# A change to a kernel

A Trainium2 kernel in raw Bass. Each change is traced through the code before it is run; then its result is given, and at the end why.

## The inputs

From the reference program:

~~~python
kernel_name = 'mk_gnn_resnorm_d4_gnn_r8_24d7ff'
~~~

The reference program's inputs, by name, type and shape:

~~~text
x: float32 [512, 512]
src: int32 [16384]
dst: int32 [16384]
edge_attr_4: float32 [16384, 4]
edge_attr_8: float32 [16384, 8]
L0_gnn_W: float32 [8, 64, 512]
L0_gnn_a: float32 [8, 128]
L1_gnn_Wq: float32 [512, 2048]
L1_gnn_bq: float32 [2048]
L1_gnn_Wk: float32 [512, 2048]
L1_gnn_bk: float32 [2048]
L1_gnn_Wv: float32 [512, 2048]
L1_gnn_bv: float32 [2048]
L1_gnn_Wskip: float32 [512, 2048]
L1_gnn_bskip: float32 [2048]
L1_gnn_Wlin: float32 [2048, 512]
L1_gnn_blin: float32 [512]
L1_gnn_gamma: float32 [512]
L1_gnn_beta: float32 [512]
L2_gnn_W_up0: float32 [128, 128]
L2_gnn_W_up1: float32 [128, 128]
L2_gnn_W_mlp1: float32 [8, 64]
L2_gnn_W_mlp2: float32 [64, 64]
L2_gnn_W_mlp3: float32 [64, 64]
L2_gnn_W_mlp4: float32 [64, 512]
L2_gnn_W_out0: float32 [256, 128]
L2_gnn_W_out1: float32 [256, 128]
L3_gnn_W1: float32 [512, 1024]
L3_gnn_att_src1: float32 [4, 256]
L3_gnn_att_dst1: float32 [4, 256]
L3_gnn_b1: float32 [1024]
L3_gnn_W2: float32 [1024, 1024]
L3_gnn_att_src2: float32 [4, 256]
L3_gnn_att_dst2: float32 [4, 256]
L3_gnn_b2: float32 [1024]
L3_gnn_fcW: float32 [1024, 512]
L3_gnn_fcb: float32 [512]
~~~

## The kernel

This version passes the check below. Parts that the changes do not touch are left out, as marked.

~~~python
from contextlib import ExitStack
import concourse.bass as bass
from concourse import mybir
F32 = mybir.dt.float32
F32R = mybir.dt.float32r
BF16 = mybir.dt.bfloat16
F16 = mybir.dt.float16
I32 = mybir.dt.int32
U32 = mybir.dt.uint32
ALU = mybir.AluOpType
ACT = mybir.ActivationFunctionType
AX = mybir.AxisListType
P = 128
N = 512
D = 512
E = 16384
NB = N // P
KB = D // P
ET = E // P
# ... lines 20 to 28 stand in the diff
EPS = 1e-5
H0, F0 = 8, 64
H1 = 4
H3, F3 = 4, 256
W3 = H3 * F3
MUL = 128
HID = 64
SILU_2MOM = 1.679177
GROUP = 8
SPLIT_PASSES = ((0, 0), (0, 1), (1, 0))
class Steps:
    def __init__(self, eng, sem, turn=0, per_turn=0):
        self.eng, self.sem, self.base, self.n, self.per_turn = eng, sem, turn * per_turn, 0, per_turn
    def link(self, instruction):
        self.mark(instruction)
        self.wait()
    def mark(self, instruction):
        instruction.then_inc(self.sem, 1)
        self.n += 1
    def wait(self):
        self.eng.wait_ge(self.sem, self.base + self.n)
    def done(self):
        assert self.n == self.per_turn, self.n
def graph_kernel(nc, x, src, dst, ea, ef, w0, a0, wq, bq, wk, bk, wv, bv, wskip, bskip, wlin, blin, gamma, beta,
# ... lines 53 to 55 left out
    with ctx:
        def sem(name):
            return ctx.enter_context(nc.semaphore(name))
        def sb(name, shape, dt=F32, where=ctx):
            return where.enter_context(nc.sbuf_tensor(name, shape, dt))
        ps = [ctx.enter_context(nc.psum_tensor(f"bank{b}", [P, 512], F32)) for b in range(8)]
        records = nc.dram_tensor("records", [NU * UNIT, REC], F32)
        xup_dram = nc.dram_tensor("xup_dram", [N, 4 * MUL], F32)
        ident = sb("ident", [P, P])
        ones = sb("ones", [P, P])
        iota = sb("iota", [P, N])
        xs = sb("xs", [P, NB, D])
        xT = sb("xT", [P, KB, N])
        count = sb("count", [P, NB, N])
        nomask = sb("nomask", [P, NB, N])
        ln_stat = sb("ln_stat", [P, NB, 6])
# ... lines 72 to 78 stand in the diff
        gamma_b = sb("gamma_b", [P, D])
        s_xbeta, s_xlast, s_h1v = sem("s_xbeta"), sem("s_xlast"), sem("s_h1v")
        s_gate_dve, s_gate_pool, s_gate_sp = sem("s_gate_dve"), sem("s_gate_pool"), sem("s_gate_sp")
        def psum4(b):
            return ps[b][:, :].rearrange("p (c n) -> p c n", c=4)
        def variances(dve, s, s_var):
# ... lines 85 to 88 left out
            dve.tensor_scalar(ln_std[:, :], ln_mv[:, :, 1], EPS, None, ALU.add).then_inc(s_var, 1)
# ... lines 90 to 94 left out
        def layernorm(dve, s, s_var, s_std, src_t, dst_t, s_done):
# ... lines 96 to 98 left out
            for c in range(NB):
                dve.tensor_scalar(dst_t[:, c, :], src_t[:, c, :], ln_mv[:, c, 0:1], ln_r[:, c:c + 1],
                                  ALU.subtract, ALU.mult).then_inc(s_done, 1)
        lay1 = ExitStack()
        wA, wB, wC = ([sb(f"w{n}{part}", [P, KB, D], F32R, lay1) for part in ("_hi", "_lo")] for n in "ABC")
# ... lines 104 to 107 left out
        s_bTp, s_bT = sem("s_bTp"), sem("s_bT")
# ... lines 109 to 120 left out
        def split_weights(pool, i, job, high_done=False):
            half, turn = job % 2, i * (3 - job % 2) + job // 2
            w = split_buffer(job)
            pool.wait_ge(s_stage[half], turn * 16 + 16)
            pool.sem_inc(s_gate_pool, 1)
            if not high_done:
                pool.tensor_scalar(w[0][:, :, :], stage[:, half, :, :], 1.0, 1.0, ALU.mult, ALU.mult).then_inc(s_wh, 1)
# ... lines 128 to 131 left out
        with ExitStack() as c0:
            def t0(name, shape, dt=F32):
                return sb(name, shape, dt, c0)
            iota_i = t0("iota_i", [P, N], I32)
            iota_h = t0("iota_h", [P, N], F16)
            tri = t0("tri", [P, P])
            fill = t0("fill", [P, NU * UNIT // P, REC])
            dst_i, src_i, tmp_i = (t0(n, [P, ET], I32) for n in ("dst_i", "src_i", "tmp_i"))
            dst_f, src_f, blk_f, loc_f, pos_f = (t0(n, [P, ET]) for n in ("dst_f", "src_f", "blk_f", "loc_f", "pos_f"))
            pos_i = t0("pos_i", [P, ET], I32)
# ... lines 142 to 148 stand in the diff
            zero_b = t0("zero_b", [P, N], BF16)
            ohd = t0("ohd", [P, 4, N], BF16)
            ohs = t0("ohs", [P, 4, N], BF16)
            w0_sb = t0("w0_sb", [P, KB, D])
            w0T = t0("w0T", [P, KB, D])
# ... lines 154 to 157 left out
            maskT = w0_sb
            diag = t0("diag", [P, NB, P])
            tsum = t0("tsum", [P, 2, N])
            esc = t0("esc", [P, 2, N])
            lsc = t0("lsc", [P, 2, N])
# ... lines 163 to 169 stand in the diff
            exT = w0T[:, 2:4, :].rearrange("p b (g n) -> p b g n", g=NB)
            y0 = fill[:, :, :].rearrange("p r k -> p (r k)")[:, 0:NB * D].rearrange("p (c d) -> p c d", c=NB)
            s_idx, s_att, s_x, s_w0, s_a0, s_fill = (sem(n) for n in ("s_idx", "s_att", "s_x", "s_w0", "s_a0", "s_fill"))
            s_const, s_ident, s_iota, s_tot, s_off = (sem(n) for n in ("s_const", "s_ident", "s_iota", "s_tot", "s_off"))
            s_loc, s_pos, s_rec = (sem(n) for n in ("s_loc", "s_pos", "s_rec"))
            s_sent = [sem(f"s_sent{b}") for b in range(2)]
            s_fillset, s_oh, s_ohfree, s_cnt, s_cs, s_sij, s_efhi = (
                sem(n) for n in ("s_fillset", "s_oh", "s_ohfree", "s_cnt", "s_cs", "s_sij", "s_efhi"))
            s_t0, s_t0c, s_xh, s_xhc, s_zero = (sem(n) for n in ("s_t0", "s_t0c", "s_xh", "s_xhc", "s_zero"))
            s_mT, s_mTc = sem("s_mT"), sem("s_mTc")
            s_v0, s_diag, s_sjb, s_ts, s_em, s_ex = (sem(n) for n in ("s_v0", "s_diag", "s_sjb", "s_ts", "s_em", "s_ex"))
            s_nm, s_xT, s_xTc, s_o, s_y, s_lm, s_ri = (sem(n) for n in ("s_nm", "s_xT", "s_xTc", "s_o", "s_y", "s_lm", "s_ri"))
            s_ln0, s_ln0r, s_lnx0, s_xT0, s_xT0c = (sem(n) for n in ("s_ln0", "s_ln0r", "s_lnx0", "s_xT0", "s_xT0c"))
            with nc.Block() as block:
                @block.sync
                def _(sp):
# ... lines 186 to 196 left out
                    sp.dma_start(records.ap().rearrange("(p r) k -> p r k", p=P), fill[:, :, :]).then_inc(s_fill, 16)
# ... lines 198 to 207 left out
                def _(pool):
                    pool.iota(iota_i[:, :], pattern=[[1, N]], base=0, channel_multiplier=0).then_inc(s_iota, 1)
                    pool.memset(ones[:, :], 1.0).then_inc(s_const, 1)
                    pool.memset(ident[:, :], 0.0).then_inc(s_const, 1)
# ... lines 212 to 221 left out
                    pool.tensor_copy(rec[:, :, R_SRC].bitcast(I32), src_i[:, :]).then_inc(s_rec, 1)
                    pool.wait_ge(s_att, 32)
                    pool.tensor_copy(rec[:, :, R_Y:R_SRC], ea_sb[:, :, :]).then_inc(s_rec, 1)
# ... lines 225 to 227 left out
                    pool.tensor_tensor(rec[:, :, R_LO:R_Y], ef_sb[:, :, :], rec[:, :, R_EF:R_LO], ALU.subtract).then_inc(s_rec, 1)
# ... lines 229 to 231 left out
                    def send(tile):
                        group = tile // GROUP
                        b, turn = group % 2, group // 2
# ... lines 235 to 245 left out
                def _(pe):
# ... lines 247 to 262 left out
                    for c in range(NB):
                        pe.matmul(ps[4 + c][:, :], zero_b[:, 0:P], zero_b[:, :], start=True, stop=False,
                                  skip_group_check=True)
# ... lines 266 to 285 left out
                    for c in range(NB):
                        mm = pe.matmul(ps[4 + c][:, :], zero_b[:, 0:P], zero_b[:, :], start=False, stop=True,
                                       skip_group_check=True)
# ... lines 289 to 294 left out
                    def turn(h, c):
# ... lines 296 to 339 left out
                def _(act):
# ... lines 341 to 353 left out
                    for c in range(NB):
                        act.wait_ge(s_xh, c + 1)
                        act.activation(xh[:, c, :], ps[c % 2][:, :], ACT.Copy).then_inc(s_xhc, 1)
                    act.wait_ge(s_stage[0], 32)
                    act.activation(split_buffer(2)[0][:, :, :], stage[:, 0, :, :], ACT.Copy).then_inc(s_wh, 1)
                    act.wait_ge(s_cnt, 1)
                    for c in range(2):
                        act.activation(count[:, c, :], ps[4 + c][:, :], ACT.Copy).then_inc(s_cs, 1)
                    def tsum_step(h, c):
                        act.wait_ge(s_sjb, h + 1)
                        act.wait_ge(s_em, h * 4 + c + 1)
                        act.activation(tsum[:, c % 2, :], ps[0][:, :], ACT.Identity,
                                       bias=sij[:, 1, c, bass.ds(h, 1)]).then_inc(s_ts, 1)
# ... lines 367 to 370 left out
                    def evac_step(h, c):
                        act.wait_ge(s_xT, h * 4 + c + 1)
                        act.wait_ge(s_o, h * 4 + c + 1)
                        act.activation(exT[:, c % 2, :, :].rearrange("p g n -> p (g n)"), ps[2 + c % 2][:, :],
                                       ACT.Copy).then_inc(s_xTc, 1)
# ... lines 376 to 394 left out
                    act.activation(bT[:, :, :].rearrange("p a b -> p (a b)"), ps[6][:, 0:48], ACT.Copy).then_inc(s_bT, 1)
                    root(act, s_ln0, s_ln0r)
                @block.vector
                def _(dve):
# ... lines 399 to 412 left out
                    s.link(dve.tensor_tensor(mask_g[:, :, :], blk_f[:, None, :].to_broadcast([P, NG, ET]),
                                             iota[:, 0:NG, None].to_broadcast([P, NG, ET]), ALU.is_equal))
                    for g in range(NG):
                        s.mark(dve.tensor_tensor_scan(scan_g[:, g, :], ones[:, :], mask_g[:, g, :], 0.0,
                                                      ALU.mult, ALU.add))
# ... lines 418 to 437 stand in the diff
                        dve.wait_ge(s_ohfree, tile + 1)
                        dve.tensor_scalar(ohd[:, k, :], iota_h[:, :], dst_f[:, bass.ds(tile, 1)], None, ALU.is_equal)
                        dve.tensor_scalar(ohs[:, k, :], iota_h[:, :], src_f[:, bass.ds(tile, 1)], None,
                                          ALU.is_equal).then_inc(s_oh, 1)
                    with dve.Fori(0, ET // 16 + 1) as i:
# ... lines 443 to 458 left out
                    with dve.Fori(0, NB) as c:
                        for k in range(ET // 8):
                            one_hots(c * (ET // 8) + (ET // 2 + k), k % 4)
                            if k % 4 == 3:
                                step = k // 4
# ... lines 464 to 477 left out
                    dve.tensor_tensor(diag[:, :, :], ident[:, None, :].to_broadcast([P, NB, P]),
                                      sij[:, 0, :, 0:1].to_broadcast([P, NB, P]), ALU.mult).then_inc(s_diag, 1)
# ... lines 480 to 489 left out
                    def diagonal(h):
                        dve.wait_ge(s_ts, h * 4 + 1)
                        dve.tensor_tensor(diag[:, :, :], ident[:, None, :].to_broadcast([P, NB, P]),
                                          sij[:, 0, :, bass.ds(h, 1)].to_broadcast([P, NB, P]), ALU.mult).then_inc(s_diag, 1)
                    def score(h, c):
                        dve.wait_ge(s_ts, h * 4 + c + 5)
                        dve.sem_inc(s_gate_dve, 1)
                        dve.tensor_tensor_reduce(esc[:, c % 2, :], tsum[:, c % 2, :], maskT[:, c, :], 1.0, -3.0e38,
                                                 ALU.mult, ALU.max, emx[:, c % 2:c % 2 + 1]).then_inc(s_em, 1)
# ... lines 499 to 517 left out
                    def head(h, first=False, last=False):
                        for c in range(NB):
                            ahead = (h, c + 1) if c < NB - 1 else (h + 1, 0)
# ... lines 521 to 544 left out
        with ExitStack() as c1:
# ... lines 546 to 567 left out
            with nc.Block() as block:
# ... lines 569 to 597 left out
                def _(pe):
# ... lines 599 to 607 left out
                    def product(bank, left, lcols, right, start=True, stop=True, wait_last=None):
                        for k in range(KB):
                            if k == KB - 1 and wait_last:
                                wait_last()
                            for n, (a, b) in enumerate(SPLIT_PASSES):
                                mm = pe.matmul(bank, left[a][:, k, lcols], right[b][:, k, :],
                                               start=(start and k == 0 and n == 0),
                                               stop=(stop and k == KB - 1 and n == len(SPLIT_PASSES) - 1),
                                               skip_group_check=True)
# ... lines 617 to 703 left out
                def _(dve):
# ... lines 705 to 715 left out
                    with dve.Fori(0, H1) as i:
# ... lines 717 to 726 left out
                        def score(c):
# ... lines 728 to 730 left out
                            dve.tensor_tensor_reduce(sm1[:, c % 2, :], ps[4 + c][:, :], nomask[:, c, :], 1.0, -3.0e38,
                                                     ALU.add, ALU.max, mx1[:, c:c + 1]).then_inc(s_free, 1)
                            dve.wait_ge(s_free, i * GROUPS + GS + c + 5)
                            dve.tensor_scalar(nm1[:, c:c + 1], mx1[:, c:c + 1], -SCALE1, None, ALU.mult).then_inc(s_nm1, 1)
# ... lines 735 to 753 left out
                        def v_low(c):
                            dve.wait_ge(s_hi, i * 20 + HV + c + 1)
                            dve.tensor_tensor(q_or_v[1][:, c, :], vt1[:, c % 2, :], q_or_v[0][:, c, :].bitcast(F32),
                                              ALU.subtract).then_inc(s_vlo, 1)
                        for c in range(NB):
# ... lines 759 to 763 left out
                            dve.tensor_tensor(vt1[:, c % 2, :], ps[4 + c][:, :], bvb[:, bass.ds(h, 1), :].rearrange("p a c -> p (a c)"),
                                              ALU.add).then_inc(s_vt, 1)
# ... lines 766 to 769 left out
                        for c in range(NB):
                            dve.wait_ge(s_hi, i * 20 + HT + c + 1)
                            dve.tensor_tensor(k_or_p[1][:, :, c * P:(c + 1) * P], psum4(4 + c),
                                              k_or_p[0][:, :, c * P:(c + 1) * P].bitcast(F32), ALU.subtract).then_inc(s_free, 1)
# ... lines 774 to 785 left out
        b3row = sb("b3row", [W3 // P, 2, P], F32, lay3)
        s_w3 = [sem(f"s_w3_{n}") for n in range(3)]
        s_b3 = sem("s_b3")
        with ExitStack() as c2:
            def t2(name, shape, dt=F32):
# ... lines 791 to 814 stand in the diff
            upper = t2("upper", [P, 1])
# ... lines 816 to 822 stand in the diff
            sg = shared[:, 0:PT * 4 * MUL].rearrange("p (i d) -> p i d", i=PT)
            mT = shared[:, 0:8 * N].rearrange("p (c h n) -> p c h n", c=4, h=2)
            mT4 = shared[:, 8 * N:9 * N]
            y2 = acc[:, 0:NB * D].rearrange("p (c d) -> p c d", c=NB)
            s_w2, s_uT, s_uTc, s_up, s_upc, s_xup = (sem(n) for n in ("s_w2", "s_uT", "s_uTc", "s_up", "s_upc", "s_xup"))
            s_rl = [sem(f"s_rl{b}") for b in range(2)]
            s_ra = [sem(f"s_ra{b}") for b in range(2)]
            s_sg = [sem(f"s_sg{i}") for i in range(PT)]
            s_h3, s_oh2, s_ohy = (sem(n) for n in ("s_h3", "s_oh2", "s_ohy"))
            s_m, s_mc, s_w, s_msg, s_sc, s_fl, s_d2 = (sem(n) for n in ("s_m", "s_mc", "s_w", "s_msg", "s_sc", "s_fl", "s_d2"))
            s_mT2, s_mT2a, s_mT2v, s_o2 = (sem(n) for n in ("s_mT2", "s_mT2a", "s_mT2v", "s_o2"))
            s_x2, s_x3in, s_wm, s_upd, s_upper, s_lows = (
# ... lines 835 to 859 stand in the diff
                        sp.dma_start(wmB[rows, rows], wm2).then_inc(s_wm, 16)
                        for half in range(2):
                            sp.dma_start(wmC[rows, u, half * HID:(half + 1) * HID], wm3).then_inc(s_wm, 16)
                    load_input(1, 1)
                    sp.dma_start(wup[:, 0, :], wup0).then_inc(s_w2, 16)
# ... lines 865 to 869 left out
                    def loads(p, b):
                        sp.wait_ge(s_m, (p - 2) * STEPS + 1)
                        sp.sem_inc(s_gate_sp, 1)
                        load_input(p, b)
                        sp.wait_ge(s_sc, (p - 2) * PT + PT + 2)
                        sp.sem_inc(s_gate_sp, 1)
                        load_records(p, b)
# ... lines 877 to 887 left out
                    LOADS = PAIRS // 2 - 1
                    assert LOADS >= W3 // P >= KB and PAIRS == 2 * (LOADS + 1)
                    with sp.Fori(0, KB) as j:
                        loads(j * 2 + 2, 0)
                        weights3(w31_sb, w31, j, s_w3[0])
                        loads(j * 2 + 3, 1)
                        weights3(w32_sb, w32, j, s_w3[1])
                        weights3(fcw_sb, fcw, j, s_w3[2])
                    with sp.Fori(KB, W3 // P) as j:
                        loads(j * 2 + 2, 0)
# ... lines 898 to 906 stand in the diff
                        if i == 0:
                            pool.wait_ge(s_rl[b], turn * 32 + 32)
                            pool.sem_inc(s_gate_pool, 1)
                        u, k = divmod(i, UT)
                        pool.indirect_dma_start(sg[:, i, :], None, xup_dram.ap()[:, :],
                                                bass.IndirectOffsetOnAxis(ap=rb[:, b, u, k, R_SRC:R_SRC + 1].bitcast(I32), axis=0))\
                            .then_inc(s_sg[i], 16)
                    def low_h3(p, b, u):
                        pool.wait_ge(s_mc, p * COPIES + (5, 7)[u])
                        pool.tensor_tensor(h3[:, b, u, :], hC[:, :], h3[:, b, u, :].bitcast(F32), ALU.subtract)\
                            .then_inc(s_h3, 1)
                    def pair(p, turn, b):
                        for i in range(PT):
                            pool.wait_ge(s_msg, p * PT + i + 1)
                            pool.sem_inc(s_gate_pool, 1)
                            gather(turn, 1 - b, i)
                            if i == 5:
                                low_h3(p + 1, 1 - b, 0)
                            if i == 7:
                                low_h3(p + 1, 1 - b, 1)
# ... lines 927 to 938 stand in the diff
                    pool.wait_ge(s_xup, 16 * NB)
                    for i in range(PT):
                        gather(0, 0, i)
                    pair(0, 0, 0)
                    with pool.Fori(0, PAIRS // 2 - 1) as j:
                        pair(j * 2 + 1, j + 1, 1)
                        pair(j * 2 + 2, j + 1, 0)
                    for i in range(PT):
                        pool.wait_ge(s_sg[i], 16 * PAIRS)
                def turn_features(pe):
                    for c in range(NB):
                        pe.wait_ge(s_x2, c + 1)
                        for m in range(4):
                            part = xs[:, c, 0:MUL] if m == 0 else xs[:, c, MUL + m - 1:D:3]
# ... lines 953 to 963 left out
                def _(pe):
                    def edge_mlp(p, turn, b, step):
                        if step == 0:
                            pe.wait_ge(s_ra[b], turn * 64 + 64)
                            if not isinstance(turn, int) or p > 0:
# ... lines 969 to 1021 stand in the diff
                    turn_features(pe)
                    edge_mlp(0, 0, 0, 2)
                    up_features(pe)
# ... lines 1025 to 1039 stand in the diff
                        for j in range(4 if n < 8 else NG):
                            if n < 8:
                                c, g = n // 2, (n % 2) * 4 + j
                                mm = pe.transpose(ps[4 + n % 4][:, j * P:(j + 1) * P],
                                                  acc[:, g * ACC_W + c * MUL:g * ACC_W + (c + 1) * MUL], ident[:, :])
                            else:
# ... lines 1046 to 1050 left out
                    for c in range(NB):
                        nodes = slice(c * P, (c + 1) * P)
                        for m in range(4):
# ... lines 1054 to 1057 left out
                            for n, (t, half) in enumerate(terms):
                                mm = pe.matmul(ps[c][:, m * MUL:(m + 1) * MUL], t, wout[:, min(m, 1), half, :],
                                               start=(n == 0), stop=(n == len(terms) - 1))
                        mm.then_inc(s_o2, 1)
                @block.scalar
# ... lines 1063 to 1073 stand in the diff
                        else:
                            u = step - 3
                            if u or not isinstance(p, int) or p > 0:
                                act.wait_ge(s_h3, p * 2 + u)
                            act.activation(hC[:, :], src_ps[:, :], ACT.Silu, scale=SILU_2MOM * HID ** -0.5).then_inc(s_mc, 1)
                            act.wait_ge(s_mc, p * COPIES + (4, 6)[u])
                            act.activation(h3[:, b, u, :], hC[:, :], ACT.Copy, scale=upper[:, :]).then_inc(s_mc, 1)
                    def rows(p, b, i):
# ... lines 1082 to 1084 left out
                        if not isinstance(p, int) or p * PT + i >= OHB:
                            act.wait_ge(s_sc, p * PT + i - OHB + 1 + 2)
                        for m in range(4):
                            ins = act.activation(ohy[:, i % OHB, m, :], oh[:, u, k, :], ACT.Copy,
                                                 scale=rb[:, b, u, k, R_Y + m:R_Y + m + 1])
                        ins.then_inc(s_ohy, 1)
                    def pair(p, b, more=True):
                        for i in range(PT):
                            if i + 2 < PT:
                                rows(p, b, i + 2)
                            elif more:
                                rows(p + 1, 1 - b, i + 2 - PT)
# ... lines 1097 to 1103 stand in the diff
                    act.wait_ge(s_uT, 1)
                    for m in (0, 1):
                        act.activation(uT[:, m, :], ps[m][:, :], ACT.Copy).then_inc(s_uTc, 1)
                    edge_mlp(0, 0, 2)
                    for c in (0, 2):
                        act.wait_ge(s_up, c + 1)
                        act.activation(xup[:, c, :], ps[c][:, :], ACT.Copy, scale=MUL ** -0.5).then_inc(s_upc, 1)
# ... lines 1111 to 1119 left out
                    for n in range(0, 9, 2):
# ... lines 1121 to 1124 left out
                                .then_inc(s_mT2a, 1)
                        else:
                            act.activation(mT4, ps[4 + n % 4][:, :], ACT.Copy).then_inc(s_mT2a, 1)
                    root(act, s_ln2, s_ln2r)
                @block.vector
# ... lines 1130 to 1137 stand in the diff
                    for c in range(NB):
                        s.mark(dve.scalar_tensor_tensor(h1[:, c, :], ps[c][:, :], ln_mv[:, c, 0:1], gamma_b[:, :],
                                                        ALU.subtract, ALU.mult))
                    dve.wait_ge(s_ln1ar, 1)
                    s.link(dve.reciprocal(ln_r[:, :], ln_std[:, :]))
# ... lines 1143 to 1157 left out
                    dve.tensor_tensor(wm4_s[1][:, :], wm4_sb[:, :], wm4_s[0][:, :].bitcast(F32), ALU.subtract).then_inc(s_w4, 1)
# ... lines 1159 to 1161 left out
                    for c in (1, 3):
                        dve.wait_ge(s_up, c + 1)
                        dve.tensor_scalar(xup[:, c, :], ps[c][:, :], MUL ** -0.5, None, ALU.mult).then_inc(s_upd, 1)
                    dve.wait_ge(s_lows, 6)
                    def one_hots(p, turn, b, u):
                        if u == 0:
                            dve.wait_ge(s_rl[b], turn * 32 + 32)
                        if not isinstance(p, int) or p > 0:
                            dve.wait_ge(s_ohy, (p * 2 + u - 1) * UT)
                            dve.sem_inc(s_gate_dve, 1)
                        dve.tensor_tensor(oh[:, u, :, :], iota[:, None, 0:GW].to_broadcast([P, UT, GW]),
# ... lines 1173 to 1215 stand in the diff
                                        ps[4 + n % 4][:, :].rearrange("p (j h n) -> p h j n", j=4, h=2)).then_inc(s_mT2v, 1)
                    for c in range(NB):
                        dve.wait_ge(s_o2, c + 1)
                        sc2 = 1.0 / (16.0 * 10.0)
                        s.mark(dve.scalar_tensor_tensor(y2[:, c, 0:MUL], ps[c][:, 0:MUL], sc2, xs[:, c, 0:MUL], ALU.mult, ALU.add))
                        dve.scalar_tensor_tensor(y2[:, c, MUL:].rearrange("p (v m) -> p m v", m=3),
                                                 ps[c][:, MUL:].rearrange("p (m v) -> p m v", m=3), sc2,
                                                 xs[:, c, MUL:].rearrange("p (v m) -> p m v", m=3),
                                                 ALU.mult, ALU.add).then_inc(s_o2c, 1)
                        s.wait()
                        dve.wait_ge(s_o2c, c + 1)
# ... lines 1227 to 1229 left out
        with ExitStack() as c3:
# ... lines 1231 to 1246 left out
            s_att3, s_b3p, s_b3T, s_loops, s_y3, s_out = (sem(n) for n in ("s_att3", "s_b3p", "s_b3T", "s_loops", "s_y3", "s_out"))
            s_ln3, s_ln3r, s_x3, s_x3c, s_v3 = (sem(n) for n in ("s_ln3", "s_ln3r", "s_x3", "s_x3c", "s_v3"))
            q = {n: sem(f"s3_{n}") for n in ("hp", "hc", "dg", "bc", "t", "l", "e", "nm", "c", "n", "p", "pc", "g", "oc",
                                             "v", "m", "d")}
            NH = 2 * NB
            def conv_tensor(pe, j, w_sb, kc, in_T):
# ... lines 1253 to 1271 left out
                def turn(t, c):
# ... lines 1273 to 1303 left out
            def conv_scalar(act, j, out_T):
# ... lines 1305 to 1323 left out
                def output(t, c):
                    act.wait_ge(q["g"], t * 4 + c + 3)
                    for f in range(FB):
                        row = (t - j * H3) * FB + f
                        ins = act.activation(out_T[:, bass.ds(row, 1), c * P:(c + 1) * P].rearrange("p a n -> p (a n)"),
# ... lines 1329 to 1495 left out
~~~

## The check

Each version is built for the chip and then run in the instruction-level simulator with its race detector on. The run must end, and the outputs must be finite and agree with the reference within bounds. A version can fail by a data race, a semaphore race, a deadlock, NaN or inf, wrong values, a read of memory that it has not written, or a refusal by the build. The simulator fills memory that was never written with NaN and refuses most reads of bytes that still belong to an earlier tile.

## Change 1, to the kernel above

~~~diff
--- before.py
+++ after.py
@@ -20,9 +20,11 @@
 UNIT = 4 * P
 GW = 64
 NG = N // GW
-NU = E // UNIT + NG
+FUNIT = 2 * P
+NF = E // FUNIT + NG
+NU = NF * FUNIT // UNIT
 PAIRS = NU // 2
-assert NU == 2 * PAIRS
+assert NU == 2 * PAIRS and NF * FUNIT == NU * UNIT
 ACC_W = 640
 R_EF, R_LO, R_Y, R_SRC, R_DST, REC = 0, 8, 16, 20, 21, 24
 NEG = -1.0e30
@@ -72,7 +74,7 @@
         ln_mv = sb("ln_mv", [P, NB, 2])
         ln_std = sb("ln_std", [P, NB])
         ln_r = sb("ln_r", [P, NB])
-        ubase = sb("ubase", [P, NU], I32)
+        ubase = sb("ubase", [P, NF], I32)
         s_stage = [sem(f"s_stage{b}") for b in range(2)]
         s_wh, s_split = sem("s_wh"), sem("s_split")
         s_b1 = sem("s_load_bias1")
@@ -142,7 +144,7 @@
             tot = t0("tot", [P, NG])
             sc = t0("sc", [P, 6, NG])
             sc_i = t0("sc_i", [P, 2, NG], I32)
-            ub_f = t0("ub_f", [P, NU])
+            ub_f = t0("ub_f", [P, NF])
             ef_sb = t0("ef_sb", [P, ET, 8])
             ea_sb = t0("ea_sb", [P, ET, 4])
             rec = t0("rec", [P, ET, REC])
@@ -163,7 +165,7 @@
             emx = t0("emx", [P, 2])
             nmx = t0("nmx", [P, 4])
             mask_g, scan_g = (t[:, :, :].rearrange("p j n -> p (j n)").rearrange("p (g t) -> p g t", g=NG) for t in (prod, esc))
-            ub_c = lsc[:, :, :].rearrange("p j n -> p (j n)")[:, 0:NU * NG].rearrange("p (u g) -> p u g", u=NU)
+            ub_c = lsc[:, :, :].rearrange("p j n -> p (j n)")[:, 0:NF * NG].rearrange("p (u g) -> p u g", u=NF)
             ex = w0T[:, 0:2, :]
             rsum = t0("rsum", [P, 4])
             rinv = t0("rinv", [P, 4])
@@ -418,20 +420,20 @@
                     s.wait()
                     dve.tensor_copy(tot[:, :], scan_g[:, :, ET - 1]).then_inc(s_tot, 1)
                     dve.wait_ge(s_off, 1)
-                    s.link(dve.tensor_scalar(sc_i[:, 0, :], ps[2][:, NG:2 * NG], float(UNIT - 1), None, ALU.add))
-                    s.link(dve.tensor_scalar(sc_i[:, 1, :], sc_i[:, 0, :], 9, None, ALU.logical_shift_right))
+                    s.link(dve.tensor_scalar(sc_i[:, 0, :], ps[2][:, NG:2 * NG], float(FUNIT - 1), None, ALU.add))
+                    s.link(dve.tensor_scalar(sc_i[:, 1, :], sc_i[:, 0, :], 8, None, ALU.logical_shift_right))
                     s.link(dve.tensor_copy(sc[:, 0, :], sc_i[:, 1, :]))
                     s.link(dve.tensor_tensor_scan(sc[:, 1, :], ones[:, 0:NG], sc[:, 0, :], 0.0, ALU.mult, ALU.add))
                     s.link(dve.tensor_tensor(sc[:, 2, :], sc[:, 1, :], sc[:, 0, :], ALU.subtract))
-                    s.link(dve.tensor_scalar(sc[:, 3, :], sc[:, 2, :], float(UNIT), -1.0, ALU.mult, ALU.add))
+                    s.link(dve.tensor_scalar(sc[:, 3, :], sc[:, 2, :], float(FUNIT), -1.0, ALU.mult, ALU.add))
                     s.link(dve.tensor_tensor(sc[:, 4, :], ps[2][:, 0:NG], sc[:, 3, :], ALU.add))
                     s.link(dve.tensor_tensor(scan_g[:, :, :], scan_g[:, :, :],
                                              sc[:, 4, :, None].to_broadcast([P, NG, ET]), ALU.add))
                     s.link(dve.tensor_tensor(scan_g[:, :, :], scan_g[:, :, :], mask_g[:, :, :], ALU.mult))
                     s.link(dve.tensor_reduce(pos_f[:, :], scan_g[:, :, :].rearrange("p g t -> p t g"), AX.X, ALU.add))
                     dve.tensor_copy(pos_i[:, :], pos_f[:, :]).then_inc(s_pos, 1)
-                    s.link(dve.tensor_tensor(ub_c[:, :, :], iota[:, 0:NU, None].to_broadcast([P, NU, NG]),
-                                             sc[:, 2, None, :].to_broadcast([P, NU, NG]), ALU.is_ge))
+                    s.link(dve.tensor_tensor(ub_c[:, :, :], iota[:, 0:NF, None].to_broadcast([P, NF, NG]),
+                                             sc[:, 2, None, :].to_broadcast([P, NF, NG]), ALU.is_ge))
                     s.link(dve.tensor_reduce(ub_f[:, :], ub_c[:, :, :], AX.X, ALU.add))
                     s.link(dve.tensor_scalar(ubase[:, :], ub_f[:, :], float(ACC_W), -float(ACC_W), ALU.mult, ALU.add))
                     def one_hots(tile, k):
@@ -791,24 +793,24 @@
                 return sb(name, shape, dt, c2)
             wup = t2("wup", [P, 2, MUL])
             EFR = 2 * (R_Y - R_EF)
-            EFP = 2 * EFR
             UT = UNIT // P
             PT = 2 * UT
             NBLK = 8
             OHB = 4
-            wmA = t2("wmA", [EFP, P])
-            wmA_t = t2("wmA_t", [EFP, P], F32R)
-            wmA_s = t2("wmA_s", [EFP, P], F32R)
-            lows = t2("lows", [EFP, 1])
+            MSGB = 4
+            FT = FUNIT // P
+            MLP_BANK, EXTRA_BANK, W_BANK = 7, 2, 3
+            wmA = t2("wmA", [EFR, P])
+            wmA_s = [t2(f"wmA{part}", [EFR, P], F32R) for part in ("_hi", "_lo")]
             wmB = t2("wmB", [P, P])
             wmC = t2("wmC", [P, 2, P])
             wm4_sb = t2("wm4_sb", [P, 4 * MUL])
             wm4_s = [t2(f"wm4{part}", [P, 4 * MUL], F32R) for part in ("_hi", "_lo")]
             wout = t2("wout", [P, 2, 2, MUL])
             rb = t2("rb", [P, 2, 2, UT, REC])
-            ra = t2("ra", [P, 2, UT, 2, 2, R_Y - R_EF])
+            ra = t2("ra", [P, 2, UT, 2, R_Y - R_EF])
             shared = t2("shared", [P, 9 * N])
-            efT = t2("efT", [EFP, UNIT], F32R)
+            efT = t2("efT", [EFR, UNIT], F32R)
             hA = t2("hA", [P, UNIT])
             hB = t2("hB", [P, UNIT])
             hC = t2("hC", [P, UNIT])
@@ -816,7 +818,7 @@
             h3 = t2("h3", [P, 2, 2, UNIT], F32R)
             oh = t2("oh", [P, 2, UT, GW])
             ohy = t2("ohy", [P, OHB, 4, GW])
-            msg = t2("msg", [P, 2, NBLK, MUL])
+            msg = t2("msg", [P, MSGB, NBLK, MUL])
             acc = t2("acc", [P, NG * ACC_W])
             uT = shared[:, 0:4 * N].rearrange("p (m n) -> p m n", m=4)
             xup = shared[:, 4 * N:8 * N].rearrange("p (c d) -> p c d", c=NB)
@@ -835,25 +837,27 @@
                 sem(n) for n in ("s_x2", "s_x3in", "s_wm", "s_upd", "s_upper", "s_lows"))
             s_ln1a, s_ln1ar, s_ln1b, s_ln1br, s_ln2, s_ln2r = (
                 sem(n) for n in ("s_ln1a", "s_ln1ar", "s_ln1b", "s_ln1br", "s_ln2", "s_ln2r"))
-            s_w4, s_gate_pe, s_o2c = (sem(n) for n in ("s_w4", "s_gate_pe", "s_o2c"))
+            s_w4, s_gate_pe, s_o2c, s_flx = (sem(n) for n in ("s_w4", "s_gate_pe", "s_o2c", "s_flx"))
             STEPS, COPIES = 5, 7
-            STEP_AT = {0: 0, 1: 1, 3: 2, 4: 3, 6: 4}
+            STEP_AT = {0: 0, 1: 1, 2: 2, 4: 3, 6: 4}
             with nc.Block() as block:
                 @block.sync
                 def _(sp):
                     def edges(u):
-                        return records.ap()[bass.ds(u * UNIT, UNIT), :].rearrange("(p t) k -> p t k", p=P)
+                        return records.ap()[bass.ds(u * UNIT, UNIT), :].rearrange("(h p t) k -> p h t k", h=UNIT // FUNIT, p=P)
                     def load_input(p, b):
                         for u in range(2):
-                            for copy in range(2):
-                                sp.dma_start(ra[:, b, :, copy, u, :], edges(p * 2 + u)[:, :, R_EF:R_Y]).then_inc(s_ra[b], 16)
+                            for h in range(UNIT // FUNIT):
+                                sp.dma_start(ra[:, b, h * FT:(h + 1) * FT, u, :], edges(p * 2 + u)[:, h, :, R_EF:R_Y])\
+                                    .then_inc(s_ra[b], 16)
                     def load_records(p, b):
                         for u in range(2):
-                            sp.dma_start(rb[:, b, u, :, :], edges(p * 2 + u)).then_inc(s_rl[b], 16)
+                            sp.dma_start(rb[:, b, u, :, :].rearrange("p (h t) k -> p h t k", h=UNIT // FUNIT), edges(p * 2 + u))\
+                                .then_inc(s_rl[b], 16)
                     load_input(0, 0)
                     sp.wait_ge(s_lows, 3)
-                    for group in range(8):
-                        u = group // 2 % 2
+                    for group in range(4):
+                        u = group // 2
                         sp.dma_start(wmA[group * 8:(group + 1) * 8, u * HID:(u + 1) * HID], wm1).then_inc(s_wm, 16)
                     for u in range(2):
                         rows = slice(u * HID, (u + 1) * HID)
@@ -898,9 +902,7 @@
                         weights3(w32_sb, w32, j, s_w3[1])
                         loads(j * 2 + 3, 1)
                         weights3(fcw_sb, fcw, j, s_w3[2])
-                    with sp.Fori(W3 // P, LOADS) as j:
-                        loads(j * 2 + 2, 0)
-                        loads(j * 2 + 3, 1)
+                    assert LOADS == W3 // P
                 @block.gpsimd
                 def _(pool):
                     def gather(turn, b, i):
@@ -927,12 +929,10 @@
                     pool.memset(wmA[:, :], 0.0).then_inc(s_lows, 1)
                     pool.memset(wmB[:, :], 0.0).then_inc(s_lows, 1)
                     pool.memset(wmC[:, :, :], 0.0).then_inc(s_lows, 1)
-                    pool.wait_ge(s_lows, 3)
-                    pool.wait_ge(s_upper, 4)
-                    pool.wait_ge(s_wm, 16 * 14)
-                    pool.tensor_scalar(wmA_t[:, :], wmA[:, :], lows[:, :], 1.0, ALU.mult, ALU.mult).then_inc(s_lows, 1)
+                    pool.wait_ge(s_wm, 16 * 10)
+                    pool.tensor_scalar(wmA_s[0][:, :], wmA[:, :], 1.0, 1.0, ALU.mult, ALU.mult).then_inc(s_lows, 1)
                     pool.wait_ge(s_lows, 4)
-                    pool.tensor_tensor(wmA_s[:, :], wmA[:, :], wmA_t[:, :].bitcast(F32), ALU.subtract).then_inc(s_lows, 1)
+                    pool.tensor_tensor(wmA_s[1][:, :], wmA[:, :], wmA_s[0][:, :].bitcast(F32), ALU.subtract).then_inc(s_lows, 1)
                     pool.memset(acc[:, :], 0.0).then_inc(s_lows, 1)
                     low_h3(0, 0, 0)
                     low_h3(0, 0, 1)
@@ -969,53 +969,60 @@
                                 pe.wait_ge(s_mc, p * COPIES - 1)
                             pe.sem_inc(s_gate_pe, 1)
                             for k in range(UT):
-                                mm = pe.transpose(ps[6][0:EFP, k * P:(k + 1) * P],
-                                                  ra[:, b, k, :, :, :].rearrange("p a u k -> p (a u k)"), ident[:, :])
+                                mm = pe.transpose(ps[MLP_BANK][0:EFR, k * P:(k + 1) * P],
+                                                  ra[:, b, k, :, :].rearrange("p u k -> p (u k)"), ident[:, :])
                         else:
-                            pe.wait_ge(s_mc, p * COPIES + min(step, 3))
+                            pe.wait_ge(s_mc, p * COPIES + step)
                             pe.sem_inc(s_gate_pe, 1)
-                            w, t = ((wmA_s[:, :], efT), (wmB[:, :], hA), (wmC[:, 0, :], hB), (wmC[:, 1, :], hB))[step - 1]
-                            mm = pe.matmul(ps[6 + step % 2][:, :], w, t[:, :], start=True, stop=True)
+                            ws, t = (((wmA_s[0][:, :], wmA_s[1][:, :]), efT), ((wmB[:, :],), hA),
+                                     ((wmC[:, 0, :],), hB), ((wmC[:, 1, :],), hB))[step - 1]
+                            for n, w in enumerate(ws):
+                                mm = pe.matmul(ps[MLP_BANK][:, :], w, t[:, :], start=(n == 0), stop=(n == len(ws) - 1))
                         mm.then_inc(s_m, 1)
                     def weights(p, b, i):
                         u, k = divmod(i, UT)
                         if k == 0:
                             pe.wait_ge(s_h3, p * 2 + u + 1)
-                        if not isinstance(p, int) or p * PT + i >= 2:
-                            pe.wait_ge(s_msg, p * PT + i - 1)
+                        if not isinstance(p, int) or p * PT + i >= 4:
+                            pe.wait_ge(s_msg, p * PT + i - 3)
                         for part in range(2):
-                            mm = pe.matmul(ps[4 + i % 2][:, :], h3[:, b, u, k * P:(k + 1) * P], wm4_s[part][:, :],
+                            mm = pe.matmul(ps[W_BANK + i % 4][:, :], h3[:, b, u, k * P:(k + 1) * P], wm4_s[part][:, :],
                                            start=(part == 0), stop=(part == 1))
                         mm.then_inc(s_w, 1)
                     def scatter(p, i):
-                        u, k = divmod(i, UT)
+                        unit, k = p * (PT // FT) + i // FT, i % FT
                         if k == 0:
-                            pe.wait_ge(s_fl, p * 2 + u + 1)
+                            pe.wait_ge(s_fl, unit + 1)
                         pe.wait_ge(s_msg, p * PT + i + 1)
                         pe.wait_ge(s_ohy, p * PT + i + 1)
                         pe.sem_inc(s_gate_pe, 1)
-                        rows, m = ohy[:, i % OHB, :, :], msg[:, i % 2, :, :]
-                        main, extra = ps[u], ps[2 + u]
+                        rows, m = ohy[:, i % OHB, :, :], msg[:, i % MSGB, :, :]
+                        main, extra = ps[i // FT % 2], ps[EXTRA_BANK]
                         lower = ((main, 0, 0, 0), (main, 1, 0, 2), (main, 2, 0, 3), (main, 3, 0, 4), (extra, 0, 1, 5))
                         upper_ = ((main, 0, 1, 1), (main, 1, 2, 1), (main, 2, 3, 1), (main, 3, 2, 6), (main, 3, 3, 7))
                         for n in range(5):
+                            if n == 4 and k == 0:
+                                pe.wait_ge(s_flx, unit + 1)
+                                pe.sem_inc(s_gate_pe, 1)
                             bank, col, y, blk = lower[n]
                             pe.matmul(bank[0:GW, col * MUL:(col + 1) * MUL], rows[:, y, :], m[:, blk, :],
-                                      start=(k == 0 and n in (0, 4)), stop=(k == UT - 1 and n >= 3), skip_group_check=True)
+                                      start=(k == 0 and n in (0, 4)), stop=(k == FT - 1 and n >= 3), skip_group_check=True)
                             bank, col, y, blk = upper_[n]
                             mm = pe.matmul(bank[GW:P, col * MUL:(col + 1) * MUL], rows[:, y, :], m[:, blk, :],
-                                           start=(k == 0 and n == 0), stop=(k == UT - 1 and n == 4), skip_group_check=True)
+                                           start=(k == 0 and n == 0), stop=(k == FT - 1 and n == 4), skip_group_check=True)
                         mm.then_inc(s_sc, 1)
                     def pair(p, turn, b, more=True):
-                        for i in range(PT):
-                            if i < PT - 1:
-                                weights(p, b, i + 1)
-                            elif more:
-                                weights(p + 1, 1 - b, 0)
-                            if more and i in STEP_AT:
-                                edge_mlp(p + 1, turn, 1 - b, STEP_AT[i])
-                            scatter(p, i)
-                    pe.wait_ge(s_wm, 16 * 14)
+                        for i in range(0, PT, 2):
+                            for ahead in (i + 2, i + 3):
+                                if ahead < PT:
+                                    weights(p, b, ahead)
+                                elif more:
+                                    weights(p + 1, 1 - b, ahead - PT)
+                            for j in (i, i + 1):
+                                if more and j in STEP_AT:
+                                    edge_mlp(p + 1, turn, 1 - b, STEP_AT[j])
+                                scatter(p, j)
+                    pe.wait_ge(s_wm, 16 * 10)
                     pe.wait_ge(s_lows, 5)
                     edge_mlp(0, 0, 0, 0)
                     edge_mlp(0, 0, 0, 1)
@@ -1025,15 +1032,16 @@
                     edge_mlp(0, 0, 0, 3)
                     edge_mlp(0, 0, 0, 4)
                     pe.wait_ge(s_w4, 1)
-                    weights(0, 0, 0)
                     pe.wait_ge(s_upc, 2)
                     pe.wait_ge(s_upd, 2)
+                    weights(0, 0, 0)
+                    weights(0, 0, 1)
                     pair(0, 0, 0)
                     with pe.Fori(0, PAIRS // 2 - 1) as j:
                         pair(j * 2 + 1, j + 1, 1)
                         pair(j * 2 + 2, j + 1, 0)
                     pair(PAIRS - 1, 0, 1, more=False)
-                    pe.wait_ge(s_fl, NU + 2)
+                    pe.wait_ge(s_fl, NF + 2)
                     for n in range(9):
                         if n >= 4:
                             pe.wait_ge(s_mT2v if n % 2 else s_mT2a, (n - 4) // 2 + 1)
@@ -1063,11 +1071,12 @@
                 def _(act):
                     act.sem_inc(s_sc, 2)
                     act.sem_inc(s_fl, 2)
+                    act.sem_inc(s_flx, 1)
                     def edge_mlp(p, b, step):
                         act.wait_ge(s_m, p * STEPS + step + 1)
-                        src_ps = ps[6 + step % 2]
+                        src_ps = ps[MLP_BANK]
                         if step == 0:
-                            act.activation(efT[:, :], src_ps[0:EFP, :], ACT.Copy).then_inc(s_mc, 1)
+                            act.activation(efT[:, :], src_ps[0:EFR, :], ACT.Copy).then_inc(s_mc, 1)
                         elif step < 3:
                             act.activation((hA, hB)[step - 1][:, :], src_ps[:, :], ACT.Silu,
                                            scale=(8 ** -0.5, SILU_2MOM * HID ** -0.5)[step - 1]).then_inc(s_mc, 1)
@@ -1097,7 +1106,7 @@
                             if more and i in STEP_AT:
                                 edge_mlp(p + 1, 1 - b, STEP_AT[i])
                     root(act, s_ln1a, s_ln1ar)
-                    act.wait_ge(s_upper, 4)
+                    act.wait_ge(s_upper, 2)
                     edge_mlp(0, 0, 0)
                     root(act, s_ln1b, s_ln1br)
                     edge_mlp(0, 0, 1)
@@ -1130,8 +1139,6 @@
                 def _(dve):
                     dve.memset(upper[0:HID, :], 0.0).then_inc(s_upper, 1)
                     dve.memset(upper[HID:P, :], 1.0).then_inc(s_upper, 1)
-                    dve.memset(lows[0:EFR, :], 0.0).then_inc(s_upper, 1)
-                    dve.memset(lows[EFR:EFP, :], 1.0).then_inc(s_upper, 1)
                     h1 = uT
                     s = Steps(dve, s_h1v, 1, NB)
                     variances(dve, s, s_ln1a)
@@ -1173,43 +1180,46 @@
                                           rb[:, b, u, :, R_DST:R_DST + 1].to_broadcast([P, UT, GW]), ALU.is_equal)\
                             .then_inc(s_oh2, 1)
                     def messages(p, turn, i):
-                        feat, w, out_ = sg[:, i, :], ps[4 + i % 2], msg[:, i % 2, :, :]
-                        dve.wait_ge(s_sc, p * PT + i + 1)
+                        feat, w, out_ = sg[:, i, :], ps[W_BANK + i % 4], msg[:, i % MSGB, :, :]
+                        if not isinstance(p, int) or p * PT + i >= MSGB:
+                            dve.wait_ge(s_sc, p * PT + i - MSGB + 1 + 2)
                         dve.wait_ge(s_sg[i], turn * 16 + 16)
                         dve.wait_ge(s_w, p * PT + i + 1)
                         dve.sem_inc(s_gate_dve, 1)
                         dve.tensor_tensor(out_[:, 0:2, :], w[:, 0:2 * MUL].rearrange("p (a v) -> p a v", a=2),
                                           feat[:, None, 0:MUL].to_broadcast([P, 2, MUL]), ALU.mult)
-                        for part in range(2):
-                            ins = dve.tensor_tensor(out_[:, 2 + part * 3:5 + part * 3, :],
-                                                    w[:, None, (2 + part) * MUL:(3 + part) * MUL].to_broadcast([P, 3, MUL]),
-                                                    feat[:, MUL:].rearrange("p (m v) -> p m v", m=3), ALU.mult)
-                        ins.then_inc(s_msg, 1)
-                    def flush(unit, u):
+                        dve.tensor_tensor(out_[:, 2:, :].rearrange("p (a m) v -> p a m v", a=2),
+                                          w[:, 2 * MUL:].rearrange("p (a v) -> p a v", a=2)[:, :, None, :].to_broadcast([P, 2, 3, MUL]),
+                                          feat[:, MUL:].rearrange("p (m v) -> p m v", m=3)[:, None, :, :].to_broadcast([P, 2, 3, MUL]),
+                                          ALU.mult).then_inc(s_msg, 1)
+                    def flush(unit, side):
                         base = dve.value_load(ubase[0:1, bass.ds(unit, 1)], min_val=0, max_val=(NG - 1) * ACC_W)
-                        dve.wait_ge(s_sc, unit * UT + UT + 2)
+                        dve.wait_ge(s_sc, unit * FT + FT + 2)
+                        t = acc[0:GW, bass.ds(base + 4 * MUL, MUL)]
+                        dve.tensor_tensor(t, ps[EXTRA_BANK][0:GW, 0:MUL], t, ALU.add).then_inc(s_flx, 1)
                         t = acc[:, bass.ds(base, 4 * MUL)]
-                        dve.tensor_tensor(t, ps[u][:, :], t, ALU.add)
-                        t = acc[0:GW, bass.ds(base + 4 * MUL, MUL)]
-                        dve.tensor_tensor(t, ps[2 + u][0:GW, 0:MUL], t, ALU.add).then_inc(s_fl, 1)
-                    def pair(p, pturn, turn, b, first=False, more=True):
+                        dve.tensor_tensor(t, ps[side][:, :], t, ALU.add).then_inc(s_fl, 1)
+                    def pair(p, turn, b, more=True):
                         for i in range(PT):
-                            messages(p, pturn, i)
-                            if i == 0 and not first:
-                                flush(p * 2 - 1, 1)
-                            if i == 4:
-                                flush(p * 2, 0)
-                            if i == 1:
-                                one_hots(p, pturn // 2 if isinstance(pturn, int) else turn - (1 - b), b, 1)
-                            if i == 5 and more:
+                            unit = p * (PT // FT) + i // FT
+                            if i + 2 < PT:
+                                messages(p, p, i + 2)
+                            elif more:
+                                messages(p + 1, p + 1, i + 2 - PT)
+                            if i % FT == 1:
+                                flush(unit, i // FT % 2)
+                            if i == 0:
+                                one_hots(p, 0, b, 1)
+                            if i == 4 and more:
                                 one_hots(p + 1, turn, 1 - b, 0)
                     one_hots(0, 0, 0, 0)
-                    pair(0, 0, 0, 0, first=True)
+                    messages(0, 0, 0)
+                    messages(0, 0, 1)
+                    pair(0, 0, 0)
                     with dve.Fori(0, PAIRS // 2 - 1) as j:
-                        pair(j * 2 + 1, j * 2 + 1, j + 1, 1)
-                        pair(j * 2 + 2, j * 2 + 2, j + 1, 0)
-                    pair(PAIRS - 1, PAIRS - 1, 0, 1, more=False)
-                    flush(NU - 1, 1)
+                        pair(j * 2 + 1, j + 1, 1)
+                        pair(j * 2 + 2, j + 1, 0)
+                    pair(PAIRS - 1, 0, 1, more=False)
                     for n in range(1, 9, 2):
                         dve.wait_ge(s_mT2, n + 1)
                         dve.tensor_copy(mT[:, n // 2, :, 4 * GW:].rearrange("p h (j n) -> p h j n", j=4),
~~~

### Trace

1. The hunks, in order.
 - Constants: FUNIT=256, NF=16384/256+8=72, NU=36, PAIRS=18.
 - `ubase`, `ub_f` and `ub_c` are widened to NF. The index computation uses FUNIT and shift 8.
 - The c2 tiles: wmA becomes hi/lo with 32 rows, `ra` is halved, `efT` has 32 rows, `msg` gets 4 slots. MLP is bank 7, extra is bank 2, W is banks 3 to 6.
 - New semaphore `s_flx`, new `STEP_AT`, and loads split by h. The last SP loop is removed.
 - Pool: weight split and waits.
 - PE: one MLP bank, weights four deep, scatter per 256 edges, new `pair` order.
 - ACT: bank, `s_flx` seed, `s_upper` 2.
 - DVE: `lows` memsets removed, messages two ahead, one merged multiply, flush every two tiles with the extra part first.

2. Counts. Needed units are at most 64+8=72=NF, and 72*256=36*512. LOADS=18//2-1=8, W3//P=8, and PAIRS==2*(8+1) holds. `ub_c` needs 72*8=576 of 1024 elements; iota has 512 columns. The `y0` view needs 2048 elements, and fill now has 144*24=3456. These close.

3. Layout. `edges` gives position (h p t) with t=2; tile k=h*2+t, so i//FT is the fine unit inside the pair. `rb`, `ra` and the scatter's `unit = p*4 + i//FT` agree. `s_ra` gets 2*2 DMAs, 64 per turn; `s_rl` gets 2, 32 per turn. Both match their waits.

4. Edge weights. `ra` gives 32 rows in order u0 hi, u0 lo, u1 hi, u1 lo. Four groups of 8 with `u = group // 2` agree. `s_wm` counts 4+6=10. Pool's removed `s_lows` wait is implied, since SP waited for 3 before the DMAs that pool now waits for. PE waits `s_lows` 5, which covers both halves. `s_upper` has two increments and ACT waits 2. The removed pool wait guarded only `lows`.

5. Does one MLP bank collide? Step 1 waits `s_mc` 7p+1, step 2 waits 7p+2, step 3 waits 7p+3, and step 4 waits 7p+4, which is the Silu that read step 3. The next step 0 waits for 7p-1, the step 4 Silu of the previous pair. Every ACT read of bank 7 precedes the next PE write.

6. W banks. For global tile g, weights waits `s_msg` >= g-3, so message g-4 has read that bank. Initially weights(0) uses bank 3, where xup c=3 stood; the waits `s_upc` 2 and `s_upd` 2 were moved ahead of it.

7. Message slots and the merged multiply. Message g waits `s_sc` >= g-1; with the seed of 2 that means g-3 scatters are complete, so scatter g-4 is done and slot g%4 is free. The first four need no wait. The merged multiply has three free dims (2,3,128), one PSUM input and one SBUF input, and writes blocks 2+3a+m as before. The Trainium skill names three 3-D patterns for this form, and the partition comes from the start address and channel count, so three free dims fit.

8. Deadlock? PE at i=0 issues weights 2 and 3, then scatters 0 and 1. DVE does message 2 at i=0, then message 3 and flush unit 0 at i=1. PE at i=2 issues weights 4 and 5 before scatter 2 waits for `s_flx`, so DVE is never starved before its flush. At PE i=6, weights(p+1,0) needs low_h3(p+1,0), which pool issues after message 5; DVE makes that at i=3. ACT step 3 was served at PE j=4. The last pair uses `more=False`. Final `s_fl`=72+2. No cycle appears.

9. PSUM reuse by scatter. Main bank: scatter of unit n waits `s_fl` >= n+1, seed 2, so flush n-2 is complete. Extra bank: `s_flx` >= n+1, seed 1, so the extra half of flush n-1 is complete. The start flags clear bank and quadrants once per unit. No PSUM collision.

10. `acc` itself is read, added to and written by DVE. Is flush n ordered after flush n-1 when both have the same base? Blocks of 64 nodes average 2048 edges, about 8 fine units, so equal bases follow each other. The Trainium skill's VectorE page says the DRAIN is not a data-visibility fence and that a same-engine read after write is treated as needing a semaphore, though it measured one intervening op removing the stale read. The kernel itself waits on its own increments in `s.link` and in `dve.wait_ge(s_o2c, c + 1)`.

11. The old chain, taking DVE as strict FIFO. flush(2p-1) stood after message 0 of pair p; messages 1 to 3 followed it; their `s_msg` released scatters 1 to 3; and flush(2p) waited for those through `s_sc`. The old flushes were therefore ordered by a semaphore path.

12. The new chain, first trip. Flush 0 comes at i=1, after message 3. Its extra add increments `s_flx` and its main add increments `s_fl`. Messages 4 and 5 follow, then flush 1 waits `s_sc` >= 1*2+2+2=6, that is, scatters 0 to 3. Scatters 2 and 3 wait `s_msg` 3 and 4, from messages 2 and 3, both issued before flush 0. Scatter 2 waits `s_fl` >= 2, the seed, and `s_flx` >= 2, flush 0's extra add. That orders the extra columns only.

13. Does another wait cover the main add? Message 4 waits `s_sc` 3, `s_sg[4]` and `s_w` 5; message 5 waits `s_sc` 4 and `s_w` 6. weights(5) waits `s_msg` 2. None rests on `s_fl` 3, which only scatter 4 waits for. In the middle, unit n at i=3: scatter n waits `s_fl` n+1, flush n-2, so the gap recurs. At i=5 `one_hots` waits only on `s_ohy` and `s_rl`. The last units are the same. Flush 1's `t = acc[:, bass.ds(base, 4 * MUL)]` read follows flush 0's write of the same 512 columns with no semaphore between, only intervening DVE instructions.

14. Space: `msg` grows by 8 KiB and `ra` shrinks by 1 KiB; the total cannot be formed from the printed lines.

15. Weighing. Arithmetic, banks, counts and progress hold. The one open place is the read-modify-write of `acc` by successive flushes: moving messages two ahead removed the path that ordered them, and `s_flx` restores it only for the extra add. A race detector that needs a semaphore for same-engine dependencies should report it on every schedule; one that credits in-order execution after intervening instructions would let it through. The forecast is a data race, with moderate confidence.

Verdict before the run: it fails with a data race (chance of passing: 39 in 100).

### Result

The version failed with a data race.

~~~text
RaceCondition: Single-core race (core 0)
READ(acc) without proper synchronization with prior op WRITE(acc) which is DVE instruction #830, but this READ is only synchronized with DVE instructions through #829.
Prior Instruction I-4991 : DVE TensorTensor out=[dt.float32@acc_set:R[DVE_tmp_4994][[5120, 128], [1, 512]]] in=[dt.float32@bank0_set:[[512, 128], [1, 512]], dt.float32@acc_set:R[DVE_tmp_4994][[5120, 128], [1, 512]]] op=AluOpType.add  update:S[s_fl]++1
Current Instruction I-5025 : DVE TensorTensor out=[dt.float32@acc_set:R[DVE_tmp_5028][[5120, 128], [1, 512]]] in=[dt.float32@bank1_set:[[512, 128], [1, 512]], dt.float32@acc_set:R[DVE_tmp_5028][[5120, 128], [1, 512]]] op=AluOpType.add  update:S[s_fl]++1
~~~

## Trying a fix

Steps 10 to 13 found this fault. The prior write of `acc`, DVE #830 (I-4991), is a bank 0 flush's main add; the racing read, I-5025, is a bank 1 flush's. The synchronized #829 fits the extra add before #830. The second add needs a wait on `s_fl` counting every earlier flush.

~~~diff
--- before.py
+++ after.py
@@ -1198,4 +1198,5 @@
                         t = acc[0:GW, bass.ds(base + 4 * MUL, MUL)]
                         dve.tensor_tensor(t, ps[EXTRA_BANK][0:GW, 0:MUL], t, ALU.add).then_inc(s_flx, 1)
+                        dve.wait_ge(s_fl, unit + 2)
                         t = acc[:, bass.ds(base, 4 * MUL)]
                         dve.tensor_tensor(t, ps[side][:, :], t, ALU.add).then_inc(s_fl, 1)
~~~

With the seed of 2, `s_fl` reaches `unit + 2` exactly when all flushes before `unit` have finished, so each main add follows the previous write of `acc`. Unit 0 needs only the seed. The extra columns are already ordered through `s_flx` and `s_sc`. The awaited increments come from earlier DVE instructions, so no cycle arises, and no tile grows. The remaining risk is a second fault that the first one hid, perhaps in the left-out lines. Chance of passing: 80 in 100.

The patched version passed the check.

The pass confirms that one wait on `s_fl` before the main add cures the fault for the check, and that no second fault shows there; the patched version was not run on a chip. The change stays whole. The wait also stands where the `base` of successive flushes differs and no order is needed. By the code, the wait could also stand before the extra add; no run tested that.

## Why change 1 failed

The deciding rule comes from the message: intervening DVE instructions give no synchronization. Before the change, each flush waited for scatters whose messages DVE had issued after the previous flush. The Trainium skill's VectorE page says DRAIN does not make such a read safe, yet measured that one intervening DVE op removed the stale read. The extra add always intervenes here.

On a chip. Only the checker objects to this; by the code and the pages no harm to the result on a chip follows (not run).

The trace in hindsight. Step 12, completed by step 13, decided it. One side fact is wrong. Step 13: "At i=5 `one_hots`"; the code calls it at i=0 and i=4. It does not touch the finding. The result settles step 15's doubt: the detector does not credit in-order DVE execution after intervening instructions. The patched version passed with the wait that step 13 found missing.

To carry over. When messages or other work are moved ahead of a read-modify-write on the same engine, retrace the semaphore path between successive updates. A semaphore incremented by an earlier instruction of the update does not cover the one issued after it.
